# Delta-rule layer and attention layer, each followed by a routed expert layer

A Trainium2 kernel in raw Bass, and a series of changes to it. Each change is traced through the code, then its result is given.

The kernel runs four layers in sequence, and the changes concern `attention_layer`. Per batch it walks eight head pairs, and per pair eight blocks `t`: the tensor engine runs `scores` into `score[h]` and `context` into `mix`, the vector engine runs `maximum` and `scale_values`, and the scalar engine runs `exponentials`. Between these, each pair but the very last also prepares the next one: `project` writes its `q`, `k` and `v` pieces into the two PSUM tensors `bank[q]`, `high` (scalar) and `low` (vector) read them out, and `piece_of` says in which iteration each piece falls. The last pair of a batch, except in the final batch, is a turn: it also normalises and transposes the next batch's input through the same banks and ends with `output` and `add_residual`. Within this layer's block each engine follows its own program, and only the layer's counting semaphores, all offset by `START`, order the engines against each other.

## The inputs

The reference program's inputs, by name, type and shape:

~~~text
L0_attn_x: float32 [4, 1024, 256]
L0_attn_Wq: float32 [256, 1024]
L0_attn_Wk: float32 [256, 1024]
L0_attn_Wv: float32 [256, 1024]
L0_attn_Wbeta: float32 [256, 16]
L0_attn_b_beta: float32 [16]
L0_attn_Wout: float32 [1024, 256]
L0_ffn_Wr: float32 [256, 8]
L0_ffn_W1: float32 [8, 256, 1024]
L0_ffn_W2: float32 [8, 1024, 256]
L1_attn_q_w: float32 [16, 64, 256]
L1_attn_q_b: float32 [16, 1, 64]
L1_attn_k_w: float32 [16, 64, 256]
L1_attn_k_b: float32 [16, 1, 64]
L1_attn_v_w: float32 [16, 64, 256]
L1_attn_v_b: float32 [16, 1, 64]
L1_attn_l_w: float32 [256, 1024]
L1_attn_l_b: float32 [1, 256]
L1_ffn_gate_w: float32 [256, 8]
L1_ffn_gate_b: float32 [8]
L1_ffn_w1: float32 [8, 256, 1024]
L1_ffn_b1: float32 [8, 1024]
L1_ffn_w2: float32 [8, 1024, 256]
L1_ffn_b2: float32 [8, 256]
~~~

## The kernel

This version passes the check below. Parts that the changes do not touch are left out, as marked.

~~~python
import numpy as np
from contextlib import ExitStack
import concourse.bass as bass
from concourse import mybir
F32 = mybir.dt.float32
F32R = mybir.dt.float32r
BF16 = mybir.dt.bfloat16
I32 = mybir.dt.int32
U32 = mybir.dt.uint32
ALU = mybir.AluOpType
ACT = mybir.ActivationFunctionType
AX = mybir.AxisListType
P = 128
B, S, D = 4, 1024, 256
H, DH = 16, 64
HP = H // 2
KD = D // P
C = 64
NCH = S // C
SUB = 16
LEVELS = 2
LN_EPS = 1e-5
NORM_EPS = 1e-12
SQ_EPS = NORM_EPS * NORM_EPS
C_ID = 0
C_ID2 = C_ID + P
C_LVL = C_ID2 + C
C_CAUSAL = C_LVL + LEVELS * C
C_OWN = C_CAUSAL + C
C_SEL = C_OWN + C
C_BLK = C_SEL + SUB
C_SAME = C_BLK + C // SUB
C_TRI = C_SAME + P
C_ONE = C_TRI + P
C_EXP = C_ONE + P
C_RANK = C_EXP + 8
C_ALL = C_RANK + 8
def shape_constants():
# ... lines 39 to 55 left out
    c[:, C_RANK:C_RANK + 8] = 8 - np.arange(8)[None]
    return c
def clear(nc, held):
    nc.clear_and_free_semaphores(held)
    nc.all_engine_barrier()
START = 2
# ... lines 62 to 65 left out
class Counts:
    def __init__(self, eng, name, n=3):
        self.eng, self.regs = eng, [eng.alloc_register(f"{name}_count{i}") for i in range(n)]
    def __call__(self, *values):
        for reg, value in zip(self.regs, values):
            self.eng.reg_mov(reg, value)
        return self.regs[:len(values)]
def delta_layer(nc, consts, x, Wq, Wk, Wv, Wbeta, b_beta, Wout, x1):
    held = []
    with ExitStack() as ctx:
        def sb(name, shape, dt=F32):
            return ctx.enter_context(nc.sbuf_tensor("dl_" + name, shape, dt))
        def sem(name):
            held.append(nc.alloc_semaphore(name="dl_" + name))
            return held[-1]
        bank = [ctx.enter_context(nc.psum_tensor(f"dl_bank{i}", [P, 512], F32)) for i in range(8)]
        BG, BP, BSP, BX, BTX, BXT = (0, 1), (2, 3), (4, 5), (0, 1), (2, 3), (4, 5)
        BXN, BBETA, BK, BV, BQ, BKT = 7, 7, (6, 7), (6, 7), (6, 7), (6, 7)
        BR, BU, BO, BN, BY = (6, 7), (6, 7), 6, 7, 6
# ... lines 85 to 108 left out
        K = sb("K", [P, B, HP, DH])
        V = sb("V", [P, B, HP, DH])
        QT = sb("QT", [P, HP, B, C])
        KT = sb("KT", [P, B, HP, C])
        PT = sb("PT", [P, B, HP, C])
        G = sb("G", [P, 2, HP, C])
# ... lines 115 to 119 left out
        TS = sb("TS", [P, 2 * HP, SUB])
        BT = sb("BT", [P, 2, LEVELS, HP, C])
        T = sb("T", [P, 2, HP, C])
        TT = sb("TT", [P, B, HP, C])
        X = sb("X", [P, 2, HP, C])
        N = sb("N", [P, B, HP, DH])
        R = sb("R", [P, B, HP, DH])
        U = sb("U", [P, B, HP, DH])
        OT = sb("OT", [P, HP, B, C])
# ... lines 129 to 146 left out
        N_WEIGHTS = 8
        ALL_WEIGHTS = 16 * N_WEIGHTS + START
        COLUMNS = 2 * (SUB - 1)
        CB = HP * SUB * SUB // 512
        def x_count(f, l, j):
            return f * (2 * LEVELS) + (2 * l + j + 1)
        def over_pairs(m):
            return m.unsqueeze(1).broadcast_to([P, HP, C])
        def over_cols(v):
            return v.unsqueeze(2).broadcast_to([P, HP, C])
        def grid(b):
            return bank[b][:].rearrange("p (a c) -> p a c", a=HP)
        SLOTS = 8 + 2 * LEVELS
        def whole(part):
            def run(c, u):
                for s in range(SLOTS):
                    part(c, u, s)
            return run
        def first(c, u):
            return isinstance(c, int) and (c, u) == (0, 0)
        def last(c, u):
            return isinstance(c, int) and (c, u) == (NCH - 1, 1)
        def steps(eng, front, pair_block, state):
            front(0, 0)
# ... lines 171 to 178 left out
        def _(sp):
            def load(dst, c, u, done):
                for h in range(2):
                    sp.dma_start(dst[C * h:C * h + C, u], x[2 * u + h, bass.ts(c, C), :]).then_inc(done[u], 16)
            load(x_ln, 0, 0, x_in)
            load(x_ln, 0, 1, x_in)
            sp.dma_start(cst[:], consts[:, 0:C_TRI]).then_inc(weights, 16)
            sp.dma_start(wk[:], Wk.rearrange("(k p) n -> p k n", p=P)).then_inc(weights, 16)
            sp.dma_start(wbeta[:], Wbeta.rearrange("(k p) n -> p k n", p=P)).then_inc(weights, 16)
            for h in range(2):
                sp.dma_start(bbeta[C * h:C * h + C, :], b_beta.rearrange("(a h) -> h a", h=2)[h:h + 1, :]
                             .broadcast_to([C, HP]), allow_slow_non_contiguous=True).then_inc(weights, 16)
            sp.dma_start(wv[:], Wv.rearrange("(k p) n -> p k n", p=P)).then_inc(weights, 16)
            sp.dma_start(wq[:], Wq.rearrange("(k p) n -> p k n", p=P)).then_inc(weights, 16)
            sp.dma_start(wout[:], Wout.rearrange("(a p) n -> p a n", p=P)).then_inc(weights, 16)
            def store(c, u):
                sp.wait_ge(y_ok, c * 2 + (u + 1 + START))
                for h in range(2):
                    sp.dma_start(x1[2 * u + h, bass.ts(c, C), :], y[C * h:C * h + C, u]).then_inc(stored[u], 16)
            load(x_res, 0, 0, r_in)
            load(x_res, 0, 1, r_in)
            with sp.Fori(0, NCH - 1) as c:
                for u in range(2):
                    sp.wait_ge(xn_ok, c * 2 + (u + 1 + START))
                    load(x_ln, c + 1, u, x_in)
                    store(c, u)
                    load(x_res, c + 1, u, r_in)
            for u in range(2):
                store(NCH - 1, u)
                sp.wait_ge(stored[u], NCH * 32 + START)
        @block.gpsimd
        def _(pool):
            pool.wait_ge(weights, ALL_WEIGHTS)
            with pool.Fori(0, 2 * NCH) as f:
                for j in range(2):
                    pool.wait_ge(own_ok, f * 2 + (j + 1 + START))
                    pool.wait_ge(coef_ps, f * (2 * CB) + START)
                    pool.tensor_tensor(spread[:, j].rearrange("p a t s -> p (a t) s"),
                                       own[:, j].rearrange("p a t -> p (a t)").unsqueeze(2)
                                       .broadcast_to([P, HP * SUB, SUB]),
                                       cst[:, C_SEL:C_SEL + SUB].unsqueeze(1).broadcast_to([P, HP * SUB, SUB]),
                                       ALU.mult).then_inc(spread_ok, 1)
                pool.wait_ge(x_ps, f * (2 * LEVELS) + START)
                for l in range(LEVELS):
                    m = cst[:, C_LVL + l * C:C_LVL + (l + 1) * C]
                    for j in range(2):
                        pool.tensor_tensor(BT[:, j, l], G[:, j], over_pairs(m), ALU.mult).then_inc(bt_ok, 1)
        @block.scalar
        def _(act):
# ... lines 228 to 259 left out
            def pair_block(c, u, state=True, front=True):
                f = c * 2 + u
                keep_v(c, u, 0)
                keep_v(c, u, 1)
                before, after = ((c - 1, 1), (c, 1)) if u == 0 else ((c, 0), (c + 1, 0))
                def slot(s):
                    if state:
                        state_part(*before, s)
                    if front:
                        front_part(*after, s)
                slot(0)
                slot(1)
# ... lines 272 to 317 left out
        def _(dve):
# ... lines 319 to 453 left out
            def pair_block(c, u, state=True, front=True):
                before, after = ((c - 1, 1), (c, 1)) if u == 0 else ((c, 0), (c + 1, 0))
                def slot(s):
                    if state:
                        state_part(*before, s)
                    if front:
                        front_part(*after, s)
                inverse(c, u, slot)
            dve.memset(N[:], 0.0).then_inc(state0, 1)
# ... lines 463 to 471 left out
        def _(pe):
            counts = Counts(pe, "dl")
            def pairs(out, lhsT, rhs):
                for a in range(HP):
                    for h in range(2):
                        rows = slice(C * h, C * h + C)
                        last = pe.matmul(out[rows, a], lhsT(rows, a), rhs(rows, a), start=True, stop=True)
                return last
            def natural(out, w, u, j):
                wh = w[:].rearrange("p k (a h d) -> p k h a d", h=2, d=DH)
                for k in range(KD):
                    for h in range(2):
                        last = pe.matmul(out[C * h:C * h + C], xc[:, u, k, C * j:C * j + C], wh[:, k, h],
                                         start=(k == 0), stop=(k == KD - 1))
                return last
            def turn_x(c, u):
                at = counts(c * 2 + (u + 1 + START), c * 4 + (2 * u - 2 + START))
                pe.wait_ge(weights, ALL_WEIGHTS)
                pe.wait_ge(xn_ok, at[0])
                if not first(c, u):
                    pe.wait_ge(n_ok, at[1])
                for k in range(KD):
# ... lines 494 to 505 left out
            def keys(c, u, j):
                pe.wait_ge(xc_ok, c * 2 + (u + 1 + START))
                if j == 1:
                    pe.wait_ge(z_ok, c * 2 + (u + 1 + START))
                elif not first(c, u):
                    pe.wait_ge(y_ok, c * 2 + (u - 1 + START))
                natural(grid(BK[j]), wk, u, j).then_inc(k_ps, 1)
# ... lines 513 to 608 left out
            def answer(c, u, j):
# ... lines 610 to 623 left out
                pairs(grid(BN), lambda r, a: K[r, b, a], lambda r, a: U[r, b, a]).then_inc(n_ps, 1)
            def project(c, u):
                pe.wait_ge(o_ok, c * 4 + (2 * u + 2 + START))
                for a in range(HP):
                    last = pe.matmul(bank[BY][:, 0:D], OT[:, a, 2 * u:2 * u + 2].rearrange("p b t -> p (b t)"),
                                     wout[:, a], start=(a == 0), stop=(a == HP - 1))
                last.then_inc(y_ps, 1)
            def state_part(c, u, s):
# ... lines 632 to 641 left out
                if s == 4:
                    project(c, u)
            def front_part(c, u, s):
                if s == 4:
# ... lines 646 to 659 left out
            def pair_block(c, u, state=True, front=True):
                before, after = ((c - 1, 1), (c, 1)) if u == 0 else ((c, 0), (c + 1, 0))
                def slot(s):
                    if state:
                        state_part(*before, s)
                    if front:
                        front_part(*after, s)
                inverse(c, u, slot)
            pe.wait_ge(weights, ALL_WEIGHTS)
# ... lines 669 to 671 left out
E_N = 8
F = 1024
NT = B * S // P
GT = 4
def expert_layer(nc, name, consts, x, Wr, br, W1, b1, W2, b2, cap, keeps_dropped, out, slots, answers):
# ... lines 677 to 680 left out
    FT = F // P
    biased = b1 is not None
    last_slot = E_N * cap - 1
    held = []
    with ExitStack() as ctx:
        def sb(n, shape, dt=F32):
            return ctx.enter_context(nc.sbuf_tensor(f"{name}_{n}", shape, dt))
        def sem(n):
            held.append(nc.alloc_semaphore(name=f"{name}_{n}"))
            return held[-1]
        bank = [ctx.enter_context(nc.psum_tensor(f"{name}_bank{i}", [P, 512], F32)) for i in range(8)]
        cst = sb("cst", [P, C_ALL])
# ... lines 693 to 733 left out
        N_CONST = 2 + (3 if biased else 0)
# ... lines 735 to 739 left out
        NB = len(blocks)
        on_act = NB if biased else NB // 2
        def over_experts(v):
            return v.unsqueeze(2).broadcast_to([P, NT, E_N])
        block = ctx.enter_context(nc.Block())
        @block.sync
        def _(sp):
            sp.dma_start(cst[:], consts).then_inc(const_in, 16)
            sp.dma_start(wr[:], Wr.rearrange("(k p) n -> p k n", p=P)).then_inc(const_in, 16)
            if biased:
                sp.dma_start(bias_r[:], br.unsqueeze(0).broadcast_to([P, E_N])).then_inc(const_in, 16)
                sp.dma_start(b2_sb[:], b2.unsqueeze(0)).then_inc(const_in, 16)
                sp.dma_start(b1_sb[:], b1.rearrange("e (f p) -> p e f", p=P),
                             allow_slow_non_contiguous=True).then_inc(const_in, 16)
            with sp.Fori(0, NT // GT) as g:
                sp.wait_ge(x_in, g * 16)
                sp.dma_start(x_all[:, bass.ts(g, GT)], x_t[:, bass.ts(g, GT)]).then_inc(x_in, 16)
            sp.wait_ge(zero_ok, 1)
            per = E_N * cap // P // 10 * D * 2
            zrow = slots.rearrange("(p r) d -> p (r d)", p=P)
            step = 4 * D if zrow.shape[1] % (4 * D) == 0 else 2 * D
            for i in range(zrow.shape[1] // step):
                sp.dma_start(zrow[:, i * step:(i + 1) * step], zero[:, 0:step]).then_inc(zeroed, 16)
            sp.wait_ge(sent, 16 * NT)
            with sp.Fori(0, E_N // 2) as i:
                for u in range(2):
                    e = i * 2 + u
                    sp.wait_ge(a_ps, (i * 2 + u) * nrow if u == 0 else i * 2 * nrow)
                    sp.dma_start(rows[:, u], slots_t[e]).then_inc(rows_in, 16)
                    sp.wait_ge(a_ok, (i * 2 + u + 1) * nrow)
                    sp.dma_start(answers_t[e], ans[:]).then_inc(a_out, 16)
            for g in range(NT // GT):
                sp.wait_ge(out_ok, GT * (g + 1))
                sp.dma_start(out_t[:, g * GT:(g + 1) * GT], got[:, g * GT:(g + 1) * GT]).then_inc(stored, 16)
            sp.wait_ge(stored, 16 * (NT // GT))
        @block.gpsimd
        def _(pool):
            pool.memset(zero[:], 0.0).then_inc(zero_ok, 1)
            n_zero = slots.shape[0] // P * D // (4 * D if slots.shape[0] // P * D % (4 * D) == 0 else 2 * D)
            pool.wait_ge(slot_ok, 2)
            pool.wait_ge(xn_kept, NT // GT)
            pool.wait_ge(zeroed, 16 * n_zero)
            for t in range(NT):
                pool.indirect_dma_start(out=slots, out_offset=bass.IndirectOffsetOnAxis(ap=slot_in[:, t:t + 1], axis=0),
                                        in_=xn_all[:, t], in_offset=None, bounds_check=last_slot,
                                        oob_is_err=False).then_inc(sent, 16)
            pool.wait_ge(a_out, 16 * E_N)
            for t in range(NT):
                pool.indirect_dma_start(out=got[:, t], out_offset=None, in_=answers,
                                        in_offset=bass.IndirectOffsetOnAxis(ap=slot_out[:, t:t + 1], axis=0),
                                        bounds_check=last_slot, oob_is_err=False).then_inc(fetched[t // GT], 16)
        @block.scalar
        def _(act):
# ... lines 793 to 807 left out
            with act.Fori(0, E_N // 2) as i:
# ... lines 809 to 813 left out
                for u in range(2):
                    e = i * 2 + u
                    for n, (f, q) in enumerate(blocks):
                        if not biased and n % 2:
                            continue
                        act.wait_ge(h_ps, e * NB + n + 1)
# ... lines 820 to 826 left out
        def _(dve):
# ... lines 828 to 895 left out
            with dve.Fori(0, E_N // 2) as i:
                for u in range(2):
                    e = i * 2 + u
                    for j in range(nrow):
                        dve.wait_ge(rT_ps, e * nrow + j + 1)
                        dve.tensor_copy(rowsT[:, :, j * rp:(j + 1) * rp],
                                        bank[j % 2][:, 0:KD * rp].rearrange("p (k t) -> p k t", k=KD)).then_inc(rT_ok, 1)
                    if not biased:
                        for n_, (f, q) in enumerate(blocks):
                            if n_ % 2 == 0:
# ... lines 906 to 926 left out
        def _(pe):
# ... lines 928 to 950 left out
            with pe.Fori(0, E_N // 2) as i:
                for u in range(2):
# ... lines 953 to 974 left out
                    for j in range(nrow):
# ... lines 976 to 984 left out
                        for f in range(FT):
                            last = pe.matmul(bank[6 + j % 2][0:rp, 0:D], hid[:, f, j * rp:(j + 1) * rp],
                                             w2[:, u, f], start=(f == 0 and not biased), stop=(f == FT - 1))
                        last.then_inc(a_ps, 1)
    clear(nc, held)
TB = S // P
def attention_layer(nc, consts, x, WqT, WkT, WvT, bq, bk, bv, WoT, bo, out):
    QH = S // 512
    UNITS = 2 * TB
    held = []
    with ExitStack() as ctx:
        def sb(n, shape, dt=F32):
            return ctx.enter_context(nc.sbuf_tensor(f"at_{n}", shape, dt))
        def sem(n):
            held.append(nc.alloc_semaphore(name=f"at_{n}"))
            return held[-1]
        score = [ctx.enter_context(nc.psum_tensor(f"at_score{i}", [P, S], F32)) for i in range(2)]
        mix = ctx.enter_context(nc.psum_tensor("at_mix", [P, S], F32))
        bank = [ctx.enter_context(nc.psum_tensor(f"at_bank{i}", [P, 512], F32)) for i in range(2)]
# ... lines 1004 to 1019 left out
        Q = sb("Q", [P, 2, 2, S], F32R)
        KH = sb("KH", [P, 2, 2, S], F32R)
        KL = sb("KL", [P, 2, 2, S], F32R)
        V = sb("V", [P, 2, TB, P])
        E = sb("E", [P, 4, S])
        top, ntop, esum, rsum = (sb(n, [P, 4]) for n in ("top", "ntop", "esum", "rsum"))
        Vs = sb("Vs", [P, 4, DH])
        CT = sb("CT", [P, HP, S])
        const_in, eps_ok, x_in, r_in, res_ok, stored = map(sem, ("const_in", "eps_ok", "x_in", "r_in", "res_ok", "stored"))
        stats, moments, std_ok, rstd_ok, xn_ok, xT_ps, xT_ok = map(
            sem, ("stats", "moments", "std_ok", "rstd_ok", "xn_ok", "xT_ps", "xT_ok"))
        q_ps, qh_ok, ql_ok, k_ps, kh_ok, kl_ok, v_ps, v_ok = map(
            sem, ("q_ps", "qh_ok", "ql_ok", "k_ps", "kh_ok", "kl_ok", "v_ps", "v_ok"))
        s_ps, top_ok, ntop_ok, e_ok, rsum_ok, vs_ok, c_ps, ct_ok = map(
            sem, ("s_ps", "top_ok", "ntop_ok", "e_ok", "rsum_ok", "vs_ok", "c_ps", "ct_ok"))
        o_ps, y_ok = sem("o_ps"), sem("y_ok")
        late_in = sem("late_in")
        w_in = [sem(f"w_in{u}") for u in range(2)]
        start_counts(nc, held)
        ALL_CONST = 16 * 3 + START
        ALL_LATE = 16 * 4 + START
        x_t = x.rearrange("b (n p) d -> b p n d", p=P)
        out_t = out.rearrange("b (n p) d -> b p n d", p=P)
        HEAD = [slice(0, DH), slice(DH, P)]
        def over_pairs(eng, body):
            def batch(b, last):
                with eng.Fori(0, HP // 2 - 1) as a2:
                    for u in range(2):
                        body(b, a2 * 2 + u, u, b * (HP // 2) + a2, False, False)
                body(b, HP - 2, 0, b * (HP // 2) + HP // 2 - 1, False, False)
                body(b, HP - 1, 1, b * (HP // 2) + HP // 2 - 1, not last, last)
            with eng.Fori(0, B - 1) as b:
                batch(b, False)
            batch(B - 1, True)
        def piece_of(t, turn, end):
            if end:
                return []
            if turn:
                return {3: [("q", 0), ("q", 1)], 4: [("k", 0)], 5: [("k", 1)], 6: [("v", 0)], 7: [("v", 1)]}.get(t, [])
            return {1: [("q", 0)], 2: [("q", 1)], 3: [("k", 0)], 4: [("k", 1)], 5: [("v", 0)], 6: [("v", 1)]}.get(t, [])
        block = ctx.enter_context(nc.Block())
        @block.sync
        def _(sp):
            def weights_of(a, parity):
                for i, wt in enumerate((WqT, WkT)):
                    sp.dma_start(wqk[:, parity, i], wt.rearrange("(k p) n -> p k n", p=P)[:, :, bass.ts(a, P)]
                                 ).then_inc(w_in[parity], 16)
            sp.dma_start(x_ln[:], x_t[0]).then_inc(x_in, 16)
            sp.dma_start(ident[:], consts[:, C_ID:C_ID + P]).then_inc(const_in, 16)
            weights_of(0, 0)
            sp.dma_start(b_q[:], bq.rearrange("(a p) -> p a", p=P), allow_slow_non_contiguous=True).then_inc(const_in, 16)
            sp.dma_start(b_k[:], bk.rearrange("(a p) -> p a", p=P), allow_slow_non_contiguous=True).then_inc(const_in, 16)
            sp.dma_start(wv[:], WvT.rearrange("(k p) n -> p k n", p=P)).then_inc(late_in, 16)
            sp.dma_start(b_v[:], bv.unsqueeze(0).broadcast_to([P, H * DH])).then_inc(late_in, 16)
            weights_of(1, 1)
            sp.dma_start(x_res[:], x_t[0]).then_inc(r_in, 16)
            sp.dma_start(b_o[:], bo.unsqueeze(0).broadcast_to([P, D])).then_inc(late_in, 16)
            sp.dma_start(wo[:], WoT.rearrange("(a p) d -> p a d", p=P)).then_inc(late_in, 16)
            def next_weights(n, a, parity):
                sp.wait_ge(k_ps, n * 2 + 2 + START)
                weights_of(a, parity)
            def batch(b, last):
                with sp.Fori(0, HP // 2 - 1) as a2:
                    for u in range(2):
                        next_weights(b * HP + a2 * 2 + u, a2 * 2 + u + 2, u)
                if not last:
                    for u in range(2):
                        next_weights(b * HP + HP - 2 + u, u, u)
                    sp.wait_ge(xn_ok, b * TB + TB + START)
                    sp.dma_start(x_ln[:], x_t[b + 1]).then_inc(x_in, 16)
                sp.wait_ge(y_ok, b * TB + TB + START)
                sp.dma_start(out_t[b], x_res[:]).then_inc(stored, 16)
                sp.wait_ge(stored, b * 16 + 16 + START)
                if not last:
                    sp.dma_start(x_res[:], x_t[b + 1]).then_inc(r_in, 16)
            with sp.Fori(0, B - 1) as b:
                batch(b, False)
            batch(B - 1, True)
        @block.gpsimd
        def _(pool):
            pool.wait_ge(late_in, ALL_LATE)
            with pool.Fori(0, B) as b:
                pool.wait_ge(r_in, b * 16 + 16 + START)
                pool.tensor_tensor(x_res[:], x_res[:], b_o[:].unsqueeze(1).broadcast_to([P, TB, D]),
                                   ALU.add).then_inc(res_ok, 1)
        @block.scalar
        def _(act):
            counts = Counts(act, "at")
            def root(b):
                act.wait_ge(moments, b * TB + TB + START)
                act.activation(std[:], mv[:, :, 1], ACT.Sqrt, bias=eps[:, 0:1]).then_inc(std_ok, 1)
            def transposed(b, u):
                act.wait_ge(xT_ps, b * 4 + u + 1 + START)
                act.activation(xT[:, :, 2 * u * P:(2 * u + 2) * P].rearrange("p k (j t) -> p k j t", j=2),
                               bank[u % 2][:].rearrange("p (k j t) -> p k j t", k=KD, j=2),
                               ACT.Copy).then_inc(xT_ok, 1)
            def high(kind, n, a, parity, q):
                cols = slice(q * 512, (q + 1) * 512)
                at = counts(n * 2 + q + 1 + START)
                act.wait_ge(const_in, ALL_CONST)
                if kind == "q":
                    act.wait_ge(q_ps, at[0])
                    for h in range(2):
                        act.activation(Q[HEAD[h], parity, h, cols], bank[q][HEAD[h]], ACT.Identity,
                                       bias=b_q[HEAD[h], bass.ds(a, 1)]).then_inc(qh_ok, 1)
                if kind == "k":
                    act.wait_ge(k_ps, at[0])
                    for h in range(2):
                        for to in range(2):
                            act.activation(KH[HEAD[to], parity, h, cols], bank[q][HEAD[h]], ACT.Identity,
                                           bias=b_k[HEAD[h], bass.ds(a, 1)]).then_inc(kh_ok, 1)
            def exponentials(n, t, h):
                i = 2 * t + h
                act.wait_ge(ntop_ok, n * UNITS + i + 1 + START)
                act.wait_ge(c_ps, n * TB + t - 1 + START)
                act.activation(E[:, i % 4], score[h][:], ACT.Exp, scale=1.0 / 8.0,
                               bias=ntop[:, i % 4:i % 4 + 1], accum_out=esum[:, i % 4:i % 4 + 1]).then_inc(e_ok, 1)
            def body(b, a, parity, twos, turn, end):
                n = b * HP + a
                for t in range(TB):
                    after = (n, t + 1) if t + 1 < TB else (n + 1, 0)
                    last = end and t == TB - 1
                    if not last:
                        exponentials(*after, 0)
                    if turn and t == 0:
                        root(b + 1)
                    for kind, q in piece_of(t, turn, end):
                        high(kind, n + 1, 0 if turn else a + 1, 1 - parity, q)
                    if not last:
                        exponentials(*after, 1)
                    if turn and t in (1, 2):
                        transposed(b + 1, 2 * t - 2)
                        transposed(b + 1, 2 * t - 1)
                at = counts(n * TB + TB + START)
                act.wait_ge(const_in, ALL_CONST)
                act.wait_ge(c_ps, at[0])
                act.activation(CT[:, bass.ds(a, 1)].rearrange("p o s -> p (o s)"), mix[:], ACT.Copy).then_inc(ct_ok, 1)
            act.wait_ge(eps_ok, 1 + START)
            root(0)
            for u in range(TB // 2):
                transposed(0, u)
            for q in range(QH):
                high("q", 0, 0, 0, q)
            for q in range(QH):
                high("k", 0, 0, 0, q)
            exponentials(0, 0, 0)
            exponentials(0, 0, 1)
            over_pairs(act, body)
        @block.vector
        def _(dve):
            counts = Counts(dve, "at")
            def statistics(b):
                dve.wait_ge(x_in, b * 16 + 16 + START)
                for j in range(TB):
                    dve.bn_stats(bn[:, j], x_ln[:, j]).then_inc(stats, 1)
                for j in range(TB):
                    at = counts(b * TB + j + 1 + START)
                    dve.wait_ge(const_in, ALL_CONST)
                    dve.wait_ge(stats, at[0])
                    dve.bn_aggr(mv[:, j], bn[:, j]).then_inc(moments, 1)
            def normalise(b):
                dve.wait_ge(std_ok, b + 1 + START)
                dve.reciprocal(rstd[:], std[:]).then_inc(rstd_ok, 1)
                dve.wait_ge(rstd_ok, b + 1 + START)
                for j in range(TB):
                    dve.tensor_scalar(xn[:, j], x_ln[:, j], mv[:, j, 0:1], rstd[:, j:j + 1],
                                      ALU.subtract, ALU.mult).then_inc(xn_ok, 1)
            def low(kind, n, a, parity, q):
                cols = slice(q * 512, (q + 1) * 512)
                if kind == "q":
                    at = counts(n * 4 + 2 * q + 2 + START)
                    dve.wait_ge(const_in, ALL_CONST)
                    dve.wait_ge(qh_ok, at[0])
                    for h in range(2):
                        dve.scalar_tensor_tensor(Q[HEAD[1 - h], parity, h, cols], bank[q][HEAD[h]],
                                                 b_q[HEAD[h], bass.ds(a, 1)], Q[HEAD[h], parity, h, cols].bitcast(F32),
                                                 ALU.add, ALU.subtract).then_inc(ql_ok, 1)
                if kind == "k":
                    at = counts(n * 8 + 4 * q + 4 + START)
                    dve.wait_ge(const_in, ALL_CONST)
                    dve.wait_ge(kh_ok, at[0])
                    for h in range(2):
                        dve.scalar_tensor_tensor(KL[HEAD[h], parity, h, cols], bank[q][HEAD[h]],
                                                 b_k[HEAD[h], bass.ds(a, 1)], KH[HEAD[h], parity, h, cols].bitcast(F32),
                                                 ALU.add, ALU.subtract).then_inc(kl_ok, 1)
                    for h in range(2):
                        dve.wait_ge(kl_ok, n * 8 + 4 * q + h + 1 + START)
                        dve.tensor_copy(KL[HEAD[1 - h], parity, h, cols],
                                        KL[HEAD[h], parity, h, cols].bitcast(F32)).then_inc(kl_ok, 1)
                if kind == "v":
                    dve.wait_ge(v_ps, n * 2 + q + 1 + START)
                    dve.tensor_tensor(V[:, parity, 4 * q:4 * q + 4], bank[q][:].rearrange("p (j d) -> p j d", j=4),
                                      b_v[:, bass.ts(a, P)].unsqueeze(1).broadcast_to([P, 4, P]),
                                      ALU.add).then_inc(v_ok, 1)
            def maximum(n, t, h):
                i = 2 * t + h
                dve.wait_ge(s_ps, n * UNITS + i + 1 + START)
                dve.tensor_reduce(top[:, i % 4:i % 4 + 1], score[h][:], AX.X, ALU.max).then_inc(top_ok, 1)
                dve.wait_ge(top_ok, n * UNITS + i + 1 + START)
                dve.tensor_scalar(ntop[:, i % 4:i % 4 + 1], top[:, i % 4:i % 4 + 1], -1.0 / 8.0, None,
                                  ALU.mult).then_inc(ntop_ok, 1)
            def scale_values(n, t, parity):
                i = 2 * t % 4
                dve.wait_ge(e_ok, n * UNITS + 2 * t + 2 + START)
                dve.reciprocal(rsum[:, i:i + 2], esum[:, i:i + 2]).then_inc(rsum_ok, 1)
                dve.wait_ge(rsum_ok, n * TB + t + 1 + START)
                dve.wait_ge(v_ok, n * 2 + t // 4 + 1 + START)
                dve.wait_ge(c_ps, n * TB + t - 1 + START)
                for h in range(2):
                    dve.tensor_scalar(Vs[:, i + h], V[:, parity, t, HEAD[h]], rsum[:, i + h:i + h + 1],
                                      None, ALU.mult).then_inc(vs_ok, 1)
            def add_residual(b):
                dve.wait_ge(res_ok, b + 1 + START)
                for j in range(TB):
                    dve.wait_ge(o_ps, b * TB + j + 1 + START)
                    dve.tensor_tensor(x_res[:, j], bank[j % 2][:, 0:D], x_res[:, j], ALU.add).then_inc(y_ok, 1)
            def body(b, a, parity, twos, turn, end):
                n = b * HP + a
                for t in range(TB):
                    after = (n, t + 1) if t + 1 < TB else (n + 1, 0)
                    scale_values(n, t, parity)
                    if not (end and t == TB - 1):
                        maximum(*after, 0)
                        maximum(*after, 1)
                    if turn and t == 0:
                        statistics(b + 1)
                    if turn and t == 1:
                        normalise(b + 1)
                    for kind, q in piece_of(t, turn, end):
                        low(kind, n + 1, 0 if turn else a + 1, 1 - parity, q)
                if turn or end:
                    add_residual(b)
            dve.memset(eps[:], LN_EPS).then_inc(eps_ok, 1)
            dve.wait_ge(const_in, ALL_CONST)
            statistics(0)
            normalise(0)
            for q in range(QH):
                low("q", 0, 0, 0, q)
            for q in range(QH):
                low("k", 0, 0, 0, q)
            maximum(0, 0, 0)
            maximum(0, 0, 1)
            dve.wait_ge(late_in, ALL_LATE)
            for q in range(QH):
                low("v", 0, 0, 0, q)
            over_pairs(dve, body)
        @block.tensor
        def _(pe):
            counts = Counts(pe, "at")
            def turn_x(b, u):
                if u < 2:
                    pe.wait_ge(v_ok, b * HP * 2 + u - 1 + START)
                else:
                    pe.wait_ge(xT_ok, b * 4 + u - 1 + START)
                pe.wait_ge(xn_ok, b * TB + 2 * u + 2 + START)
                for k in range(KD):
                    for j in range(2):
                        last = pe.transpose(bank[u % 2][:, (k * 2 + j) * P:(k * 2 + j + 1) * P],
                                            xn[:, 2 * u + j, k * P:(k + 1) * P], ident[:])
                last.then_inc(xT_ps, 1)
            def project(kind, b, outputs, n, a, parity, twos, q):
                if kind == "q":
                    at = counts(n * 2 + q - 1 + START, b * 4 + 4 + START, outputs * TB + START)
                    pe.wait_ge(const_in, ALL_CONST)
                    pe.wait_ge(w_in[parity], twos * 32 + 32 + START)
                    pe.wait_ge(v_ok, at[0])
                    pe.wait_ge(xT_ok, at[1])
                    pe.wait_ge(y_ok, at[2])
                if kind == "k":
                    at = counts(n * 4 + 2 * q + 2 + START)
                    pe.wait_ge(const_in, ALL_CONST)
                    pe.wait_ge(ql_ok, at[0])
                if kind == "v":
                    at = counts(n * 8 + 4 * q + 2 + START)
                    pe.wait_ge(const_in, ALL_CONST)
                    pe.wait_ge(kl_ok, at[0])
                    for j in range(4):
                        for k in range(KD):
                            last = pe.matmul(bank[q][:, j * P:(j + 1) * P], xT[:, k, (4 * q + j) * P:(4 * q + j + 1) * P],
                                             wv[:, k, bass.ts(a, P)], start=(k == 0), stop=(k == KD - 1))
                    last.then_inc(v_ps, 1)
                else:
                    for k in range(KD):
                        last = pe.matmul(bank[q][:], wqk[:, parity, 0 if kind == "q" else 1, k],
                                         xT[:, k, q * 512:(q + 1) * 512], start=(k == 0), stop=(k == KD - 1))
                    last.then_inc(q_ps if kind == "q" else k_ps, 1)
            def scores(n, t, h, parity):
                i = 2 * t + h
                pe.wait_ge(e_ok, n * UNITS + i - 1 + START)
                if i == 0:
                    pe.wait_ge(ql_ok, n * 4 + 4 + START)
                    pe.wait_ge(kl_ok, n * 8 + 8 + START)
                for part in (KH, KL):
                    for q in range(QH):
                        last = pe.matmul(score[h][:, q * 512:(q + 1) * 512], part[:, parity, h, t * P:(t + 1) * P],
                                         Q[:, parity, h, q * 512:(q + 1) * 512], start=part is KH, stop=part is KL)
                last.then_inc(s_ps, 1)
            def context(n, t):
                pe.wait_ge(vs_ok, n * UNITS + 2 * t + 2 + START)
                if t == 0:
                    pe.wait_ge(ct_ok, n + START)
                for q in range(QH):
                    for h in range(2):
                        i = (2 * t + h) % 4
                        last = pe.matmul(mix[HEAD[h], q * 512:(q + 1) * 512], Vs[:, i],
                                         E[:, i, q * 512:(q + 1) * 512], start=(t == 0), stop=(t == TB - 1))
                last.then_inc(c_ps, 1)
            def output(b, end):
                pe.wait_ge(ct_ok, b * HP + HP + START)
                for j in range(TB):
                    if j == 0:
                        pe.wait_ge(v_ok, 2 * B * HP + START if end else (b + 1) * HP * 2 + 2 + START)
                    if j >= 2:
                        pe.wait_ge(y_ok, b * TB + j - 1 + START)
                    for a in range(HP):
                        last = pe.matmul(bank[j % 2][:, 0:D], CT[:, a, j * P:(j + 1) * P], wo[:, a],
                                         start=(a == 0), stop=(a == HP - 1))
                    last.then_inc(o_ps, 1)
            def body(b, a, parity, twos, turn, end):
                n = b * HP + a
                for t in range(TB):
                    after = (n, t + 1) if t + 1 < TB else (n + 1, 0)
                    its = parity if t + 1 < TB else 1 - parity
                    last = end and t == TB - 1
                    if not last:
                        scores(*after, 0, its)
                    for kind, q in piece_of(t, turn, end):
                        project(kind, b + 1 if turn else b, b, n + 1, 0 if turn else a + 1, 1 - parity, twos + parity, q)
                    if not last:
                        scores(*after, 1, its)
                    context(n, t)
                    if turn and t in (1, 2):
                        turn_x(b + 1, 2 * t - 2)
                        turn_x(b + 1, 2 * t - 1)
                if turn or end:
                    output(b, end)
            pe.wait_ge(const_in, ALL_CONST)
            for u in range(TB // 2):
                turn_x(0, u)
            for kind in ("q", "k"):
                for q in range(QH):
                    project(kind, 0, 0, 0, 0, 0, 0, q)
            scores(0, 0, 0, 0)
            scores(0, 0, 1, 0)
            pe.wait_ge(late_in, ALL_LATE)
            for q in range(QH):
                project("v", 0, 0, 0, 0, 0, 0, q)
            over_pairs(pe, body)
    clear(nc, held)
def seq_kernel(nc, consts, x, Wq, Wk, Wv, Wbeta, b_beta, Wout, Wr, W1, W2,
               WqT, bq, WkT, bk, WvT, bv, WoT, bo, gate_w, gate_b, w1, b1, w2, b2, out):
    def scratch(name, shape):
        return nc.dram_tensor(name, shape, F32, kind="Internal").ap()
    x1, x2, x3 = (scratch(n, [B, S, D]) for n in ("x1", "x2", "x3"))
    cap0, cap1 = int(1.25 * B * S / E_N), 160
    slots0, answers0 = scratch("slots0", [E_N * cap0, D]), scratch("answers0", [E_N * cap0, D])
    slots1, answers1 = scratch("slots1", [E_N * cap1, D]), scratch("answers1", [E_N * cap1, D])
    delta_layer(nc, consts, x, Wq, Wk, Wv, Wbeta, b_beta, Wout, x1)
    expert_layer(nc, "m0", consts, x1, Wr, None, W1, None, W2, None, cap0, True, x2, slots0, answers0)
    attention_layer(nc, consts, x2, WqT, WkT, WvT, bq, bk, bv, WoT, bo, x3)
    expert_layer(nc, "m1", consts, x3, gate_w, gate_b, w1, b1, w2, b2, cap1, False, out, slots1, answers1)
def kernel(**inputs):
    import concourse.bacc as bacc
    from concourse.bass_utils import run_bass_kernel_spmd
    def rows(name):
        a = np.asarray(inputs[name])
        return np.ascontiguousarray(a.reshape(-1, a.shape[-1]).T)
    flat = lambda name: np.ascontiguousarray(np.asarray(inputs[name]).reshape(-1))
    plain = lambda name: np.ascontiguousarray(inputs[name])
    arrays = {"consts": shape_constants()}
    for n in ("x", "Wq", "Wk", "Wv", "Wbeta", "b_beta", "Wout"):
        arrays["L0_attn_" + n] = plain("L0_attn_" + n)
    for n in ("Wr", "W1", "W2"):
        arrays["L0_ffn_" + n] = plain("L0_ffn_" + n)
    for n in ("q", "k", "v", "l"):
        arrays[f"L1_attn_{n}_w"] = rows(f"L1_attn_{n}_w")
        arrays[f"L1_attn_{n}_b"] = flat(f"L1_attn_{n}_b")
    for n in ("gate_w", "gate_b", "w1", "b1", "w2", "b2"):
        arrays["L1_ffn_" + n] = plain("L1_ffn_" + n)
    nc = bacc.Bacc("TRN2", target_bir_lowering=False, num_devices=1)
    args = [nc.dram_tensor(n, a.shape, mybir.dt.from_np(a.dtype), kind="ExternalInput").ap() for n, a in arrays.items()]
    out = nc.dram_tensor("out", (B, S, D), F32, kind="ExternalOutput").ap()
    seq_kernel(nc, *args, out)
    r = run_bass_kernel_spmd(nc, [arrays], core_ids=[0])
    return r.results[0]["out"]
~~~

## The check

Each version is built for the chip and then run in the instruction-level simulator with its race detector on. The run must end, and the outputs must be finite and agree with the reference within bounds. A version can fail by a data race (a PSUM bank conflict among them), a semaphore race, a deadlock, NaN or inf, wrong values, a read of memory that it has not written, or a refusal by the build. The simulator fills memory that was never written with NaN and refuses most reads of bytes that still belong to an earlier tile.

## Change 1, to the kernel above

~~~diff
--- before.py
+++ after.py
@@ -1055,8 +1055,8 @@
             if end:
                 return []
             if turn:
-                return {3: [("q", 0), ("q", 1)], 4: [("k", 0)], 5: [("k", 1)], 6: [("v", 0)], 7: [("v", 1)]}.get(t, [])
-            return {1: [("q", 0)], 2: [("q", 1)], 3: [("k", 0)], 4: [("k", 1)], 5: [("v", 0)], 6: [("v", 1)]}.get(t, [])
+                return {3: [("q", 0), ("q", 1)], 5: [("k", 0), ("k", 1)], 7: [("v", 0), ("v", 1)]}.get(t, [])
+            return {0: [("q", 0)], 1: [("q", 1)], 3: [("k", 0)], 4: [("k", 1)], 6: [("v", 0)], 7: [("v", 1)]}.get(t, [])
         block = ctx.enter_context(nc.Block())
         @block.sync
         def _(sp):
@@ -1139,14 +1139,13 @@
                 for t in range(TB):
                     after = (n, t + 1) if t + 1 < TB else (n + 1, 0)
                     last = end and t == TB - 1
+                    for kind, q in piece_of(t - 1, turn, end):
+                        high(kind, n + 1, 0 if turn else a + 1, 1 - parity, q)
                     if not last:
                         exponentials(*after, 0)
+                        exponentials(*after, 1)
                     if turn and t == 0:
                         root(b + 1)
-                    for kind, q in piece_of(t, turn, end):
-                        high(kind, n + 1, 0 if turn else a + 1, 1 - parity, q)
-                    if not last:
-                        exponentials(*after, 1)
                     if turn and t in (1, 2):
                         transposed(b + 1, 2 * t - 2)
                         transposed(b + 1, 2 * t - 1)
~~~

The change spreads the `q`, `k` and `v` pieces over other iterations and makes the scalar engine run `high` one iteration later, ahead of both `exponentials`. Two things are to be checked: whether every `qh_ok` and `kh_ok` count that `low` awaits can be posted without depending on vector work queued behind that `low`, and whether each `bank[q]` is drained before `project` or `turn_x` rewrites it.

In vector iteration `t` both `maximum(*after, ...)` calls stand ahead of `low`. `high` for the same pieces opens scalar iteration `t + 1`, behind the two `exponentials` of iteration `t`. Those need `ntop_ok` from these same `maximum` calls and `c_ps` of `context` up to `t - 1`, which an earlier `scale_values` feeds. `high` also needs `q_ps` or `k_ps` of tensor iteration `t`, where `project` for `q` awaits counts fed by earlier iterations, and `project` for `k` awaits a `low` of vector iteration 3 at 5 in a turn, else of 0 at 3 and of 1 at 4. Iteration 7 holds only `v`, for which `high` posts nothing. No count depends on work behind the waiting `low`.

For `bank[q]`, a `q` piece awaits `v_ok` at `n * 2 + q - 1`, the previous pair's `v` read, and `xT_ok` at `b * 4 + 4`, all four `transposed` reads. `k` awaits `ql_ok` at `n * 4 + 2 * q + 2`, reads that followed `qh_ok`; `v` awaits `kl_ok` at `n * 8 + 4 * q + 2`, both `scalar_tensor_tensor` reads. `turn_x` awaits `v_ok`, then `xT_ok`. After a turn, `q` 0 at `t` 0 awaits `y_ok` at `outputs * TB`, all eight `add_residual` reads. Every rewrite follows its reads by count.

Verdict: it passes the check.

Result: the version passed the check.

## Change 2, on top of change 1

~~~diff
--- before.py
+++ after.py
@@ -1244,8 +1244,10 @@
                         statistics(b + 1)
                     if turn and t == 1:
                         normalise(b + 1)
-                    for kind, q in piece_of(t, turn, end):
+                    for kind, q in piece_of(t - 1, turn, end):
                         low(kind, n + 1, 0 if turn else a + 1, 1 - parity, q)
+                for kind, q in piece_of(TB - 1, turn, end):
+                    low(kind, n + 1, 0 if turn else a + 1, 1 - parity, q)
                 if turn or end:
                     add_residual(b)
             dve.memset(eps[:], LN_EPS).then_inc(eps_ok, 1)
~~~

The change makes the vector engine run `low` for the previous iteration's pieces and adds a call after the loop for the last iteration's. Two things are to be checked: whether the `v_ok` counts from the trailing `low` arrive before `output` and the next pair need them, and whether each `ql_ok` or `kl_ok` that `project` awaits can be posted without `maximum` first needing later `scores`.

At `t` 7 the tensor engine projects `v` 1, and in a turn also `v` 0. Their `low` now follows the vector loop and awaits `v_ps`, which needs `kl_ok` from vector iteration 6 in a turn and 5 otherwise. The `maximum` calls of iteration 7 stand ahead of it, and their `scores` need `kl_ok` from those same iterations and `ql_ok` from iteration 4 in a turn and 2 otherwise. Behind it come `add_residual` and the next pair's `scale_values`. `output` awaits `v_ok` at `(b + 1) * HP * 2 + 2`, and the next body's `q` pieces at `t` 0 and 1, or `turn_x` if that body is a turn, await `v_ok` too; the trailing calls complete these counts without needing `output` or any later `scores`.

A piece projected in tensor iteration p, below 7, gets its `low` at the end of vector iteration p + 1, behind `maximum` calls that need both `scores` of tensor iteration p + 1. `high` opens scalar iteration p + 1, so it is no obstacle. A `project` in iteration p + 2 or later therefore finds those `scores` ahead of itself. The tables give 3, 5, 7 in a turn and 0, 3, 6 and 1, 4, 7 outside it, so each awaited count arrives.

Verdict: it passes the check.

Result: the version passed the check.

## Change 3, to the kernel above

~~~diff
--- before.py
+++ after.py
@@ -1245,8 +1245,10 @@
                         statistics(b + 1)
                     if turn and t == 1:
                         normalise(b + 1)
-                    for kind, q in piece_of(t, turn, end):
+                    for kind, q in piece_of(t - 1, turn, end):
                         low(kind, n + 1, 0 if turn else a + 1, 1 - parity, q)
+                for kind, q in piece_of(TB - 1, turn, end):
+                    low(kind, n + 1, 0 if turn else a + 1, 1 - parity, q)
                 if turn or end:
                     add_residual(b)
             dve.memset(eps[:], LN_EPS).then_inc(eps_ok, 1)
~~~

The change moves each vector-engine `low` one iteration later, with a trailing call after the loop, and leaves the piece tables and the scalar engine's `high` as they were. Two things are to be checked: whether the `ql_ok` that `project` awaits for `k` in a turn can be posted before `maximum` needs `scores` queued behind that `project`, and whether `bank[q]` stays intact until the later `low` reads it.

The turn table puts `q` 0 and `q` 1 at 3 and `k` 0 at 4. The first turn is pair 7 preparing pair 8, so `project` for `k` 0 awaits `ql_ok` at 8 * 4 + 2 = 34, counted without `START`. Pairs 0 to 7 have posted 32. The missing two come from `low` for `q` 0, which now closes vector iteration 4, behind both `maximum` calls for block 5. The second of these needs `s_ps` at 7 * 16 + 11 + 1 = 124. Tensor iteration 4 runs `scores(*after, 0)`, which makes 123, then the `k` 0 `project`, and only then `scores(*after, 1)`.

The circle closes: the tensor engine holds at `k` 0 for `ql_ok` 34 with 32 posted, the vector engine holds in `maximum` for `s_ps` 124 with 123 posted, and each missing count stands behind the other's wait.

`bank[q]` itself is protected, since `k` awaits `ql_ok`, `v` awaits `kl_ok` and `q` awaits `v_ok`. Outside a turn `k` 0 at 3 follows `q` 0 at 1, two iterations apart, so the engines first stop in this turn.

Verdict: it deadlocks.

Result: the version deadlocked.

~~~text
DeadlockException: Deadlock detected!
simulate(): machine quiescent with 20 timeline(s) still parked — deadlock:
  Core 0: PE waits for DVE, DVE waits for PE.
  The program has branches, so an instruction said to be still to come may never run.
  Core 0: PE is stuck at I-10044 (Matmult, kernel.py:1305): at_ql_ok (Sem115) is 3
~~~

## Change 4, on top of change 2

~~~diff
--- before.py
+++ after.py
@@ -1055,8 +1055,8 @@
             if end:
                 return []
             if turn:
-                return {3: [("q", 0), ("q", 1)], 5: [("k", 0), ("k", 1)], 7: [("v", 0), ("v", 1)]}.get(t, [])
-            return {0: [("q", 0)], 1: [("q", 1)], 3: [("k", 0)], 4: [("k", 1)], 6: [("v", 0)], 7: [("v", 1)]}.get(t, [])
+                return {3: [("q", 0), ("q", 1)], 4: [("k", 0)], 5: [("k", 1)], 6: [("v", 0)], 7: [("v", 1)]}.get(t, [])
+            return {1: [("q", 0)], 2: [("q", 1)], 3: [("k", 0)], 4: [("k", 1)], 5: [("v", 0)], 6: [("v", 1)]}.get(t, [])
         block = ctx.enter_context(nc.Block())
         @block.sync
         def _(sp):
~~~

The change puts the `q`, `k` and `v` pieces back on their earlier iterations while `high` and `low` keep running one iteration behind `project`. Two things are to be checked: whether every non-turn `project` finds its `bank[q]` already read by `high` and `low`, and whether in a turn `low` can post the `ql_ok` awaited at `t` 4 without `maximum` needing `scores` issued after that wait.

Outside a turn `q` is at 1 and 2, `k` at 3 and 4, `v` at 5 and 6, and each `low` closes the vector iteration after its `project`. `k` 0 at 3 awaits `ql_ok` from the end of vector iteration 2, and `k` 1 at 4 from the end of 3. `v` awaits `kl_ok` from 4 and 5, and the next body's `q` awaits `v_ok` from 6 and 7. Every `low` for `q` or `k` first awaited the `qh_ok` or `kh_ok` of its `high`, and a `v` piece is read by `low` alone, so all reads of `bank[q]` precede the rewrite, and the `scores` that the awaited `low` stands behind are ahead of the waiting `project`.

In a turn `q` 0 and `q` 1 are at 3 and `k` 0 is at 4. For pair 8, `k` 0 needs `ql_ok` at 34 without `START`; 32 are posted. `low` for `q` 0 closes vector iteration 4, after `maximum(*after, 1)` for block 5, which needs `s_ps` at 124. `scores(*after, 0)` brings 123, and `scores(*after, 1)` is issued after the `k` 0 wait. `high` can post `qh_ok` in scalar iteration 4, but `low` is never reached. Tensor and vector engine hold each other for good.

Verdict: it deadlocks.

Result: the version deadlocked.

~~~text
DeadlockException: Deadlock detected!
simulate(): machine quiescent with 16 timeline(s) still parked — deadlock:
  Core 0: DVE waits for PE, PE waits for DVE.
  The program has branches, so an instruction said to be still to come may never run.
  Core 0: DVE is stuck at I-8023 (TensorReduce, kernel.py:1216): at_s_ps (Sem121) is 125 and must be >= 126. PE I-9098 (Matmult, kernel.py:1315) adds 1 on each pass of its loop, and PE is stuck in that loop at I-10042; 125 more instructions would add to it.
  Core 0: PE is stuck at I-10042 (Matmult, kernel.py:1304): at_ql_ok (Sem115) is 34 and must be >= 36. DVE I-7143 (TensorScalarPtr, kernel.py:1193) adds 1 on each pass of its loop, and DVE is stuck in that loop at I-8023; 27 more instructions would add to it.
[cut]
~~~

## Change 5, to the kernel above

~~~diff
--- before.py
+++ after.py
@@ -1277,9 +1277,9 @@
                         last = pe.transpose(bank[u % 2][:, (k * 2 + j) * P:(k * 2 + j + 1) * P],
                                             xn[:, 2 * u + j, k * P:(k + 1) * P], ident[:])
                 last.then_inc(xT_ps, 1)
-            def project(kind, b, outputs, n, a, parity, twos, q):
+            def project(kind, b, n, a, parity, twos, q):
                 if kind == "q":
-                    at = counts(n * 2 + q - 1 + START, b * 4 + 4 + START, outputs * TB + START)
+                    at = counts(n * 2 + q - 1 + START, b * 4 + 4 + START, b * TB + START)
                     pe.wait_ge(const_in, ALL_CONST)
                     pe.wait_ge(w_in[parity], twos * 32 + 32 + START)
                     pe.wait_ge(v_ok, at[0])
@@ -1344,7 +1344,7 @@
                     if not last:
                         scores(*after, 0, its)
                     for kind, q in piece_of(t, turn, end):
-                        project(kind, b + 1 if turn else b, b, n + 1, 0 if turn else a + 1, 1 - parity, twos + parity, q)
+                        project(kind, b + 1 if turn else b, n + 1, 0 if turn else a + 1, 1 - parity, twos + parity, q)
                     if not last:
                         scores(*after, 1, its)
                     context(n, t)
@@ -1358,12 +1358,12 @@
                 turn_x(0, u)
             for kind in ("q", "k"):
                 for q in range(QH):
-                    project(kind, 0, 0, 0, 0, 0, 0, q)
+                    project(kind, 0, 0, 0, 0, 0, q)
             scores(0, 0, 0, 0)
             scores(0, 0, 1, 0)
             pe.wait_ge(late_in, ALL_LATE)
             for q in range(QH):
-                project("v", 0, 0, 0, 0, 0, 0, q)
+                project("v", 0, 0, 0, 0, 0, q)
             over_pairs(pe, body)
     clear(nc, held)
 def seq_kernel(nc, consts, x, Wq, Wk, Wv, Wbeta, b_beta, Wout, Wr, W1, W2,
~~~

The change drops the `outputs` parameter of `project` and computes the `y_ok` threshold for `q` pieces from `b`, which a turn passes as `b + 1`. Two things are to be checked: whether the `y_ok` count awaited in a turn can be reached before `output` and `add_residual` of the current batch run, and whether outside a turn the threshold still covers the last `add_residual` reads of `bank[q]`.

Only `add_residual` posts `y_ok`, one count per block and eight per batch. In a turn the vector engine calls it after its loop over `t`, and each count needs an `o_ps` from `output(b, end)`, which the tensor engine runs after its own loop. The first turn is in batch 0, and the `q` 0 piece at `t` 3 receives `b + 1`, so it awaits `y_ok` at 1 * 8 = 8, counted without `START`; 0 are posted. The `output` that leads to those eight stands behind this `project` in the tensor program.

The vector engine is held too. In its iteration 3, `maximum` for block 4, head 1 needs `s_ps` at 7 * 16 + 9 + 1 = 122. `scores(*after, 0)` brought 121, and `scores(*after, 1)` is queued behind the waiting `project`, so `add_residual` is out of reach from both sides.

Outside a turn `project` receives the current `b`, and `b * TB` counts all eight reads of `bank[j % 2]` for every earlier batch, so that place stays covered. The circle forms in the turn, where the tensor engine waits for its own later `output`.

Verdict: it deadlocks.

Result: the version deadlocked.

~~~text
DeadlockException: Deadlock detected!
simulate(): machine quiescent with 18 timeline(s) still parked — deadlock:
  Core 0: PE waits for DVE, DVE waits for PE.
  The program has branches, so an instruction said to be still to come may never run.
  Core 0: PE is stuck at I-10006 (Matmult, kernel.py:1303): at_y_ok (Sem130) is 2 and must be >= 10. DVE I-8155 (TensorTensor, kernel.py:1235) would add 1, but comes 73 instructions after I-8006, where DVE is stuck; 15 more instructions would add to it.
  Core 0: DVE is stuck at I-8006 (TensorReduce, kernel.py:1217): at_s_ps (Sem121) is 123 and must be >= 124. PE I-9100 (Matmult, kernel.py:1314) adds 1 on e
~~~
